# A change to a kernel

A Trainium2 kernel in raw Bass. Each change is traced through the code before it is run; then its result is given, and at the end why.

## The inputs

From the reference program:

~~~python
kernel_name = 'mk_seq_preln_d1_jaxref_r4_13ca23'
~~~

The reference program's inputs, by name, type and shape:

~~~text
L0_attn_x: float32 [8, 512, 256]
L0_attn_wq: float32 [256, 256]
L0_attn_wk: float32 [256, 256]
L0_attn_wv: float32 [256, 256]
L0_attn_wo: float32 [256, 256]
L0_attn_wg1: float32 [256, 128]
L0_attn_wg2: float32 [128, 256]
L0_attn_norm_w: float32 [256]
L0_ffn_centroids: float32 [8, 256]
L0_ffn_ln_g: float32 [8, 256]
L0_ffn_ln_b: float32 [8, 256]
L0_ffn_w1: float32 [8, 1024, 256]
L0_ffn_b1: float32 [8, 1024]
L0_ffn_w2: float32 [8, 256, 1024]
L0_ffn_b2: float32 [8, 256]
~~~

## The kernel

This version passes the check below. Parts that the changes do not touch are left out, as marked.

~~~python
from contextlib import ExitStack
from collections import namedtuple
import numpy as np
import concourse.bass as bass
from concourse import mybir
ALU = mybir.AluOpType
ACT = mybir.ActivationFunctionType
F32 = mybir.dt.float32
BF16 = mybir.dt.bfloat16
F32R = mybir.dt.float32r
I32 = mybir.dt.int32
U8 = mybir.dt.uint8
AX_X = mybir.AxisListType.X
P = 128
EPS = 1e-5
Step = namedtuple("Step", "half par of")
def before(s, n):
    v = s.par - n
    return Step(s.half + v // s.of, v % s.of, s.of)
def number(s):
    return s.half * s.of + s.par
def need(eng, sem, per, s, k):
    base = per * s.par + k + 1
    if not isinstance(s.half, int):
        eng.wait_ge(sem, s.half * (s.of * per) + base)
    elif s.of * per * s.half + base > 1:
        eng.wait_ge(sem, s.of * per * s.half + base)
def start_at_one(eng, sems):
    for s in sems:
        eng.sem_inc(s, 1)
def build_program(nc, x, wq, wk, wv, wo, wg1, wg2, norm_w, centroids_t, ln_g, ln_b, w1_t, b1, w2_t, b2, out):
    NSEQ, T, D = x.shape
    G1 = wg1.shape[1]
    E = b2.shape[0]
    F = w1_t.shape[1] // (E * (D // P))
    TJ = T // P
    DC = D // P
    H = D // P
    NCH = H * TJ
    FC = F // P
    N = NSEQ * T
    NT = N // P
    TILES = NT + E - 1
    TS = TILES + 1
    LEVELS = 7
    HALF = P // 2
# ... lines 47 to 49 left out
    SLOTS = 4
    PAIRS = NCH // 2
    LAST = (TILES - 1) // SLOTS
    assert D == 2 * P and T == 4 * P and G1 == P and NSEQ % 2 == 0 and E == 8
    rows = nc.dram_tensor("routed_rows", (N, RW), F32, kind="Internal").ap()
    ctx = ExitStack()
    with ctx:
        def sb(name, shape, dt):
            return ctx.enter_context(nc.sbuf_tensor(name, shape, dt))
        def sem(name):
# ... lines 60 to 66 stand in the diff
            def __init__(self, at, end):
                self.at, self.end = at, end
            def take(self, n):
                self.at += n
                assert self.at <= self.end, (self.at, self.end)
                return arena[:, self.at - n:self.at]
            def take_rounded(self, name, n):
                self.take(n)
                return nc.alloc_sbuf_tensor_at(name, [P, n], F32R, offset=arena_at + 4 * (self.at - n))[:, :]
# ... lines 76 to 94 left out
        lay = Layout(PHASE1_AB, ARENA)
# ... lines 96 to 98 left out
        x1 = lay.take(TJ * D)
        xn2 = lay.take(TJ * D)
        xn2_t = lay.take(DC * T)
        row_sb = lay.take(TJ * RW + 4)[:, 0:TJ * RW]
        wo_sb = lay.take(DC * D)
# ... lines 104 to 119 stand in the diff
        is_max = lay2.take(WIDE)
        first = lay2.take(NT)
        onehot = lay2.take(WIDE)
        count_e = lay2.take(WIDE)
        cum_e = lay2.take(WIDE)
        place = is_max
        slot = lay2.take(NT)
        slot_i = lay2.take(NT).bitcast(I32)
        hi_i = lay2.take(NT).bitcast(I32)
        lo_i = lay2.take(NT).bitcast(I32)
        hi_f = lay2.take(NT)
        lo_f = lay2.take(NT)
        small = lay2.take(12 * E)
        ntile_i = lay2.take(2 * E).bitcast(I32)
        ge_f = lay2.take(TS * E)
        texp_f = lay2.take(TS)
# ... lines 136 to 148 stand in the diff
        b_col = sb("b_col", [P, E * DC], F32)
        b1_col = sb("b1_col", [P, E * FC], F32)
# ... lines 151 to 157 stand in the diff
        take_idx = sb("take_idx", [P, TS], I32)
        put_idx = sb("put_idx", [P, TS], I32)
        take_now = sb("take_now", [P, SLOTS], I32)
        put_now = sb("put_now", [P, SLOTS], I32)
        aff_best = sb("aff_best", [P, TJ], F32)
        stat = {n: sb(f"{n}_stat", [P, TJ, 6], F32) for n in "xouz"}
        mom = {n: sb(f"{n}_mom", [P, TJ, 2], F32) for n in "xouz"}
        var_eps = {n: sb(f"{n}_vareps", [P, TJ], F32) for n in "xouz"}
        rstd = {n: sb(f"{n}_rstd", [P, TJ], F32) for n in "xouz"}
        shift = {n: sb(f"{n}_shift", [P, TJ], F32) for n in "xouz"}
        bank_a = [ctx.enter_context(nc.psum_tensor(f"bank_a{i}", [P, 512], F32)) for i in range(2)]
        bank_l = [ctx.enter_context(nc.psum_tensor(f"bank_l{i}", [P, 512], F32)) for i in range(2)]
        bank_b = [ctx.enter_context(nc.psum_tensor(f"bank_b{i}", [P, 512], F32)) for i in range(2)]
        bank_c = [ctx.enter_context(nc.psum_tensor(f"bank_c{i}", [P, 512], F32)) for i in range(2)]
        s_x = [sem(f"x_loaded{i}") for i in range(2)]
        s_xres = sem("xres_loaded")
        s_row_out = sem("rows_stored")
# ... lines 175 to 179 left out
        s_w2 = sem("w2_loaded")
        s_b2 = sem("b2_loaded")
        s_const = sem("constants_ready")
# ... lines 183 to 190 left out
        s_xn = sem("xn_ready")
        s_tp = sem("xn_transposed")
        s_xnt = sem("xnt_ready")
        s_kz = sem("kz_done")
        s_k = sem("k_ready")
        s_f = sem("f_ready")
        s_f0 = sem("decay0_ready")
        s_qz = sem("qz_done")
        s_qs = sem("q_sigmoid_ready")
        s_q = sem("q_ready")
        s_g1z = sem("g1z_done")
        s_g1 = sem("g1_ready")
        s_vz = sem("vz_done")
        s_v = sem("v_ready")
        s_gz = sem("gatez_done")
        s_gate = sem("gate_ready")
# ... lines 207 to 210 left out
        s_at0 = sem("attn_diag_set")
        s_lev = sem("level_scores")
        s_up = sem("level_update")
        s_mix = sem("keys_mixed")
        s_pick = sem("level_picked")
        s_k7 = sem("k_transposed")
        s_kt = sem("k_tok_ready")
# ... lines 218 to 221 left out
        s_on = sem("on_ready")
        s_ot = sem("on_transposed")
        s_ont = sem("ont_ready")
        s_y = sem("proj_done")
        s_x1 = sem("x1_ready")
        s_xn2 = sem("xn2_ready")
        s_t2 = sem("xn2_transposed")
        s_xn2t = sem("xn2t_ready")
        s_affz = sem("aff_done")
        s_best = sem("best_ready")
        s_aff = sem("aff_ready")
        s_alpha = sem("alpha_ready")
        s_base = sem("base_ready")
        s_zn = sem("zn_ready")
# ... lines 236 to 239 left out
        s_idx = sem("indices_ready")
        s_take = sem("take_idx_ready")
        s_rows = [sem(f"rows_gathered{i}") for i in range(SLOTS)]
        s_zt = sem("z_transposed")
# ... lines 244 to 254 stand in the diff
        s_put = sem("put_idx_ready")
        s_out = [sem(f"rows_out{i}") for i in range(SLOTS)]
        s_mask = sem("mask_made")
        def tiles(buf, w=D):
# ... lines 259 to 263 left out
        def halves(ap, l):
            return ap.rearrange("p (n two h) -> p n two h", two=2, h=2 ** l)
# ... lines 266 to 268 left out
        def strided(base, at, *dims):
            return bass.AP(base.tensor, base.offset + at, [list(base.ap[0]), *[list(d) for d in dims]])
        K_EVEN, Q_EVEN, Q_ODD, K_ODD = 0, P, 2 * P, 3 * P
        PAIR = 4 * P
        def keys(buf, h=None):
            n = PAIRS if h is None else PAIRS // H
            return strided(buf, 0 if h is None else h * n * PAIR, [PAIR, n], [K_ODD - K_EVEN, 2], [1, P])
# ... lines 276 to 306 left out
        def need_apart(eng, sem, per, s, k):
            need(eng, sem, per, s, k)
            eng.sem_inc(s_held, 1)
# ... lines 310 to 317 left out
        def expert_of(t):
            if isinstance(t.half, int):
                return tile_expert[0:1, number(t):number(t) + 1]
            return tile_expert[0:1, bass.ds(number(t), 1)]
# ... lines 322 to 345 left out
        def exists(t):
            return not isinstance(t.half, int) or number(t) < TILES
        @block.sync
        def _(sp):
            sp.sem_inc(s_row_out, 16)
# ... lines 351 to 354 left out
            def step(a, b, c, nxt):
                if nxt is not None and b is not None:
                    need_apart(sp, s_xn, TJ, b, TJ)
                    sp.dma_start(tiles(x_sb[nxt.par]), seq_rows(x_t, nxt)).then_inc(s_x[nxt.par], 16)
                if b is not None:
                    need_apart(sp, s_x1, 2, b, 0)
                    sp.dma_start(tiles(x_res), seq_rows(x_t, b)).then_inc(s_xres, 16)
                if c is not None:
                    need_apart(sp, s_zn, TJ, c, TJ)
                    need_apart(sp, s_base, 1, c, 1)
                    need_apart(sp, s_alpha, 1, c, 1)
                    sp.dma_start(seq_rows(rows_t, c), tiles(row_sb, RW)).then_inc(s_row_out, 16)
                if a is None and b is not None:
                    need(sp, s_o, 2, b, 2)
                    need(sp, s_og, 2, b, 2)
                    for e in range(E):
                        w = slice(e * FC * D, (e + 1) * FC * D)
                        sp.dma_start(w2_sb[:, w], w2_t[:, w]).then_inc(s_w2, 16)
            pipeline(sp, step)
            need(sp, s_y, 2, Step(NSEQ // 2 - 1, 1, 2), 2)
            sp.wait_ge(s_row_out, 16 * NSEQ + 16)
            sp.dma_start(b2_sb, b2.rearrange("e f -> (e f)").partition_broadcast(P)).then_inc(s_b2, 16)
        @block.gpsimd
        def _(pool):
            start_at_one(pool, [*s_ve.values(), *s_rstd.values(), s_tree, s_qk, s_q0, s_base, s_take, s_put])
            made = 0
            def own(ins):
                nonlocal made
                made += 1
                ins.then_inc(s_setup, 1)
                pool.wait_ge(s_setup, made)
            own(pool.memset(ident[:, :], 0.0))
            own(pool.affine_select(out=ident[:, :], in_=ident[:, :], compare_op=ALU.not_equal, fill=1.0, base=0,
                                   pattern=[[-1, P]], channel_multiplier=1))
            pool.memset(minus_half[:, :], -0.5)
# ... lines 390 to 399 stand in the diff
                for side in range(2):
                    pool.wait_ge(s_setup, made + 1 + side * 2 * LEVELS)
                    for l in range(LEVELS):
                        h = 2 ** l
                        for odd in range(2):
# ... lines 405 to 407 left out
                            pool.affine_select(out=view, in_=view, compare_op=ALU.is_ge, fill=0.0,
                                               base=(1 + odd) * h - 1 if side else -odd * h,
                                               pattern=[[-sign * 2 * h, HALF // h], [0, h]],
                                               channel_multiplier=sign).then_inc(s_setup, 1)
                pool.wait_ge(s_setup, made + 1 + 4 * LEVELS)
                pool.sem_inc(s_mask, 1)
# ... lines 414 to 418 left out
            def step(a, b, c, nxt):
                if c is not None:
                    need(pool, s_on, TJ, c, 0)
                    norm("o", c)
                if a is not None:
                    dec = decay[a.par]
                    need(pool, s_f0, H, a, H)
                    need(pool, s_state, 5, before(a, 2), 5)
                    for l in range(1, LEVELS + 1):
                        if l > 1:
                            need(pool, s_tree, LEVELS, a, l - 1)
                        two = tree(dec, l - 1).rearrange("p (n two) -> p n two", two=2)
                        pool.tensor_tensor(tree(dec, l), two[:, :, 0], two[:, :, 1], ALU.mult).then_inc(s_tree, 1)
                if c is not None:
                    need(pool, s_xn2, TJ, c, 0)
                    norm("u", c)
                if a is not None:
                    need(pool, s_q, H, a, H)
                    need(pool, s_k, H, a, H)
                    need(pool, s_dz, H, a, 0)
                    pool.tensor_tensor(split_chunks(qk), split_chunks(q_raw), keys(kq[a.par]), ALU.mult).then_inc(s_qk, 1)
                    need(pool, s_o, 2, before(a, 2), 2)
                    pool.tensor_tensor(queries(kq[a.par]), q_raw.rearrange("p (m s) -> p m s", s=2 * P),
                                       tree(dec, 0).rearrange("p (m s) -> p m s", s=2 * P), ALU.mult).then_inc(s_q0, 1)
                if nxt is not None:
                    need(pool, s_xn, TJ, nxt, 0)
                    norm("x", nxt)
                if c is not None:
                    need(pool, s_zn, TJ, c, 0)
                    norm("z", c)
                    need(pool, s_xn2, TJ, c, TJ)
                    pool.wait_ge(s_row_out, number(c) * 16 + 16)
                    pool.tensor_tensor(tiles(row_sb, RW)[:, :, D:2 * D], tiles(x1), tiles(xn2), ALU.add).then_inc(s_base, 1)
# ... lines 452 to 457 stand in the diff
                p = t.par
                need(pool, s_yo, 1, before(t, SLOTS), 1)
                pool.tensor_copy(take_now[:, p:p + 1], column(take_idx, t)).then_inc(s_take, 1)
                need_apart(pool, s_take, 1, t, 1)
                pool.indirect_dma_start(out=gathered[p], out_offset=None, in_=rows,
                                        in_offset=bass.IndirectOffsetOnAxis(ap=take_now[:, p:p + 1], axis=0)).then_inc(s_rows[p], 16)
            def scatter(t):
                p = t.par
                if not isinstance(t.half, int) or t.half > 0:
# ... lines 467 to 469 left out
                need_apart(pool, s_yo, 1, t, 1)
                pool.indirect_dma_start(out=out, out_offset=bass.IndirectOffsetOnAxis(ap=put_now[:, p:p + 1], axis=0),
                                        in_=y_out[p], in_offset=None, bounds_check=N - 1, oob_is_err=False).then_inc(s_out[p], 16)
            for p in range(SLOTS):
                gather(Step(0, p, SLOTS))
            def turn(t):
                if exists(before(t, -SLOTS)):
                    gather(before(t, -SLOTS))
                scatter(t)
            rounds(pool, turn)
            for p in range(SLOTS):
# ... lines 481 to 487 stand in the diff
            act.dma_start(wo_sb.rearrange("p (c n) -> p c n", c=DC), wo.rearrange("(c p) n -> p c n", p=P)).then_inc(s_wo_in, 16)
            act.dma_start(norm_col[:, :], norm_w).then_inc(s_wo_in, 16)
            act.dma_start(cent_sb[:, :], centroids_t).then_inc(s_small, 16)
            act.dma_start(g_col[:, :], ln_g).then_inc(s_small, 16)
            act.dma_start(b_col[:, :], ln_b).then_inc(s_small, 16)
            act.dma_start(b1_col[:, :], b1).then_inc(s_small, 16)
            for e in range(E):
                act.dma_start(w1_sb[:, e * DC * F:(e + 1) * DC * F], w1_t[:, e * DC * F:(e + 1) * DC * F]).then_inc(s_w1, 16)
            def copy(dst, src):
                return act.activation(dst, src, ACT.Copy)
            def mix(b, l, h):
                need(act, s_lev, H * LEVELS, b, H * (l - 1) + h + 1 if l > 0 else 0)
                if l == 0:
                    need(act, s_k, H, b, h + 1)
                for odd in range(2):
                    if l > 0:
                        need(act, s_up, 2 * H * LEVELS, b, 2 * (H * (l - 1) + h) + odd + 1)
                    copy(mixed_to(k_mix[l % 2], h, l, odd), mixed_from(kq[b.par], h, l, odd)).then_inc(s_mix, 1)
            def normed(n, dst, src, s, j, done):
                act.activation(dst, tiles(src)[:, j], ACT.Identity, bias=shift[n][:, j:j + 1],
                               scale=rstd[n][:, j:j + 1]).then_inc(done, 1)
            def x_norm(a):
                need(act, s_shift["x"], 1, a, 1)
                need(act, s_tp, DC, a, 0)
                for j in range(TJ):
                    normed("x", tiles(xn)[:, j], x_sb[a.par], a, j, s_xn)
            def xn_copy(a, i):
# ... lines 515 to 517 left out
                copy(xn_t[:, i * T:(i + 1) * T], bank_a[i][:, :]).then_inc(s_xnt, 1)
            def k_sigmoid(a, h):
                need(act, s_kz, H, a, h + 1)
                if h == 0:
                    need(act, s_k7, 1, before(a, 2), 1)
                act.activation(keys(kq[a.par], h), split_chunks(bank_a[h][:, :]), ACT.Sigmoid).then_inc(s_k, 1)
            def one_minus_k(a, h):
                if h == 0:
                    need(act, s_up, 2 * H * LEVELS, before(a, 2), 2 * H * LEVELS)
                need(act, s_k, H, a, h + 1)
                act.activation(split_chunks(tree(decay[a.par], 0)[:, h * T:(h + 1) * T]), keys(kq[a.par], h), ACT.Copy,
                               bias=1.0, scale=-1.0).then_inc(s_f, 1)
            def q_sigmoid(a, h):
# ... lines 531 to 534 left out
                act.activation(q_raw[:, h * T:(h + 1) * T], bank_a[h][:, :], ACT.Sigmoid).then_inc(s_qs, 1)
# ... lines 536 to 538 left out
            def o_copy(c, i):
# ... lines 540 to 542 left out
                copy(o_t[:, i * T:(i + 1) * T], bank_c[i][:, :]).then_inc(s_ont, 1)
            def g1_copy(a):
                need(act, s_g1z, 1, a, 1)
                copy(g1_t, bank_a[0][:, :]).then_inc(s_g1, 1)
            def k_tok_copies(b):
                need(act, s_k7, 1, b, 1)
                need(act, s_kv, 2, b, 0)
                copy(k_tok[:, 0:512], bank_b[0][:, :]).then_inc(s_kt, 1)
                copy(k_tok[:, 512:768], bank_b[1][:, 0:256]).then_inc(s_kt, 1)
# ... lines 552 to 558 left out
            def xn2_copies(c):
                need(act, s_affz, 1, c, 0)
                for i in range(DC):
                    need(act, s_t2, DC, c, i + 1)
                    copy(xn2_t[:, i * T:(i + 1) * T], bank_c[i][:, :]).then_inc(s_xn2t, 1)
            def v_copy(a, i):
# ... lines 565 to 567 left out
                copy(v_sb[a.par][:, i * 512:(i + 1) * 512], bank_a[1 - i][:, :]).then_inc(s_v, 1)
            def gate_sigmoid(a, i):
# ... lines 570 to 572 left out
                act.activation(gate[a.par][:, i * 512:(i + 1) * 512], bank_a[1 - i][:, :], ACT.Sigmoid).then_inc(s_gate, 1)
            def affinities(c):
                need(act, s_affz, 1, c, 1)
                need(act, s_best, 1, c, 1)
                copy(aff_of(c), bank_c[0][:, 0:TJ * E]).then_inc(s_aff, 1)
                act.activation(tiles(row_sb, RW)[:, :, 2 * D], aff_best[:, :], ACT.Sigmoid).then_inc(s_alpha, 1)
            def zn_norm(c):
                need(act, s_shift["z"], 1, c, 1)
                act.wait_ge(s_row_out, number(c) * 16 + 16)
# ... lines 582 to 624 left out
                of(c, affinities)
            x_norm(Step(0, 0, 2))
            pipeline(act, step)
            act.wait_ge(s_small, 64)
            act.wait_ge(s_idx, 3)
# ... lines 630 to 662 stand in the diff
            start_at_one(pe, [s_tp, s_kz, s_qz, s_g1z, s_vz, s_gz, s_dz, s_lev, s_k7, s_kv, s_o, s_ot, s_y, s_t2, s_affz, s_zt, s_h, s_ye])
            def level(b, l, h):
                buf = kq[b.par]
                if l == 0:
                    need(pe, s_q0, 1, b, 1)
                need(pe, s_mix, 2 * H * LEVELS, b, 2 * (H * l + h + 1))
                need(pe, s_pick, 2 * LEVELS, b, 2 * max(l - 1, 0))
                for m in range(h * PAIRS // H, (h + 1) * PAIRS // H):
                    bank = bank_l[l % 2][:, m * P:(m + 1) * P].rearrange("p (two n h) -> p two n h", two=2, h=2 ** l)
                    ins = pe.matmul(bank, k_mix[l % 2][:, m * P:(m + 1) * P], level_queries(buf, m, l), start=True, stop=True)
                ins.then_inc(s_lev, 1)
            def transposes(a, i):
                need(pe, s_xn, TJ, a, TJ)
                need(pe, s_at0, H, a, 0)
                for j in range(TJ):
                    m = pe.transpose(bank_a[i][:, j * P:(j + 1) * P], tiles(xn)[:, j, i * P:(i + 1) * P], ident[:, :])
# ... lines 679 to 682 left out
            def k_proj(a, h, i):
                need(pe, s_xnt, DC, a, max(h, i) + 1)
                m = channels(wk_sb, D, h, bank_a[h], i)
                if i == DC - 1:
                    m.then_inc(s_kz, 1)
            def q_proj(a, h, i):
                need(pe, s_k, H, a, h + 1)
                m = channels(wq_sb, D, h, bank_a[h], i)
                if i == DC - 1:
                    m.then_inc(s_qz, 1)
            def g1_proj(a):
                need(pe, s_q, H, a, 1)
                for i in range(DC):
                    m = channels(wg1_sb, G1, 0, bank_a[0], i)
                m.then_inc(s_g1z, 1)
            def v_proj(a, half):
                if half == 0:
                    need(pe, s_q, H, a, 2)
                else:
                    need(pe, s_g1, 1, a, 1)
                for j in range(2):
                    for i in range(DC):
                        t0 = i * T + (2 * half + j) * P
# ... lines 706 to 708 left out
            def gate_proj(a, half):
                need(pe, s_g1, 1, a, 1)
                need(pe, s_v, 2, a, half + 1)
                for j in range(2):
                    t0 = (2 * half + j) * P
                    m = pe.matmul(bank_a[1 - half][:, j * D:(j + 1) * D], g1_t[:, t0:t0 + P], wg2_sb[:, :], start=True, stop=True)
                m.then_inc(s_gz, 1)
            def diagonal(a, h):
                need(pe, s_qk, 1, a, 1)
                need(pe, s_gate, 2, a, h + 1)
                pe.matmul(bank_a[1 - h][:, :], ones[:, :], qk[:, h * T:(h + 1) * T], start=True, stop=True).then_inc(s_dz, 1)
# ... lines 720 to 740 left out
            def outputs(b, half, between=None):
                need(pe, s_pick, 2 * LEVELS, b, 2 * LEVELS)
                need(pe, s_state, 5, b, 5)
                for c in (2 * half, 2 * half + 1):
                    for h in range(H):
                        dst = bank_b[half][:, c % 2 * D + h * P:c % 2 * D + (h + 1) * P]
                        t0 = h * T + c * P
# ... lines 748 to 767 left out
            def out_proj(c, half, j):
                need(pe, s_ont, DC, c, DC)
                for i in range(DC):
                    t0 = i * T + (2 * half + j) * P
# ... lines 772 to 790 left out
            def step(a, b, c, nxt):
# ... lines 792 to 830 left out
                if a is None:
# ... lines 832 to 840 left out
                if b is not None:
                    outputs(b, 0, None if c is None else lambda n: affinity(c, n))
                of(a, diagonal, 1)
                of(b, outputs, 1)
            pe.wait_ge(s_const, 1)
            pe.wait_ge(s_wqk, 32)
            pe.wait_ge(s_wvg, 48)
            pe.wait_ge(s_wo, DC)
# ... lines 849 to 855 stand in the diff
                for t in range(g * NT // 4, (g + 1) * NT // 4):
                    m = pe.matmul(bank_b[1][:, 0:3 * TS], lo_hot[:, t * P:(t + 1) * P], hi_hot[:, t * 3 * TS:(t + 1) * 3 * TS],
                                  start=(t == 0), stop=(t == NT - 1))
            m.then_inc(s_inv, 1)
            def z_transposes(t):
                p = t.par
                pe.wait_ge(s_rows[p], t.half * 16 + 16)
                need(pe, s_xl, DC, t, 0)
                for i in range(DC):
# ... lines 865 to 892 stand in the diff
            z_transposes(Step(0, 0, SLOTS))
            z_transposes(Step(0, 1, SLOTS))
            up(Step(0, 0, SLOTS))
            pe.wait_ge(s_w2, 16 * E)
            def turn(t):
                if exists(before(t, -1)):
                    up(before(t, -1))
                if exists(before(t, -2)):
                    z_transposes(before(t, -2))
                down(t)
            rounds(pe, turn)
# ... lines 904 to 910 stand in the diff
            def moments(n, s):
                for j in range(TJ):
                    need_apart(dve, s_stat[n], TJ, s, j + 1)
                    dve.bn_aggr(mom[n][:, j, :], stat[n][:, j, :]).then_inc(s_mom[n], 1)
            def stats(n, src, s):
                sums(n, src, range(TJ))
# ... lines 917 to 921 left out
            def x_stats(a):
                dve.wait_ge(s_x[a.par], a.half * 16 + 16)
                stats("x", x_sb[a.par], a)
            def update(b, l, h):
                need(dve, s_lev, H * LEVELS, b, H * l + h + 1)
                if l > 0:
                    need(dve, s_tree, LEVELS, b, l)
                    need(dve, s_up, 2 * H * LEVELS, b, 2 * (H * (l - 1) + h + 1))
                for second in range(2):
                    half = updated(kq[b.par], h, l, second)
                    dve.tensor_tensor(half, half, factor(decay[b.par], h, l, second), ALU.mult).then_inc(s_up, 1)
            def pick(b, l):
                if l == 0:
                    need_apart(dve, s_at0, H, b, H)
                else:
                    need_apart(dve, s_pick, 2 * LEVELS, b, 2 * l)
                for odd in range(2):
                    m0 = (2 * l + odd) * PAIRS * HALF
                    mask = masks[:, m0:m0 + PAIRS * HALF].rearrange("p (m n h) -> p m n h", m=PAIRS, h=2 ** l)
                    scores = bank_l[l % 2][:, :].rearrange("p (m two s) -> p m two s", m=PAIRS, two=2)[:, :, odd, :]
                    dve.copy_predicated(picked(attn_t[b.par], l, odd), mask, scores.rearrange("p m (n h) -> p m n h", h=2 ** l)).then_inc(s_pick, 1)
            def attn_diagonal(a, h):
                need(dve, s_o, 2, before(a, 2), 2)
                need(dve, s_dz, H, a, h + 1)
                dve.tensor_tensor(attn_t[a.par][:, h * T:(h + 1) * T].rearrange("p (n t) -> p n t", t=P),
                                  bank_a[1 - h][:, :].rearrange("p (n t) -> p n t", t=P),
                                  ident[:, :].unsqueeze(1).broadcast_to([P, TJ, P]), ALU.mult).then_inc(s_at0, 1)
            def largest(c):
                need(dve, s_affz, 1, c, 1)
                need(dve, s_alpha, 1, c, 0)
                dve.tensor_reduce(aff_best[:, :], bank_c[0][:, 0:TJ * E].rearrange("p (j e) -> p j e", e=E), AX_X,
                                  ALU.max).then_inc(s_best, 1)
            def decays(a, h):
                need(dve, s_f, H, a, h + 1)
                f = tree(decay[a.par], 0)[:, h * T:(h + 1) * T]
                dve.scalar_tensor_tensor(out=f, in0=f, scalar=0.5, in1=f, op0=ALU.is_equal,
                                         op1=ALU.subtract).then_inc(s_f0, 1)
# ... lines 959 to 962 left out
            def residual(c, half):
                need(dve, s_y, 2, c, half + 1)
                if half == 0:
                    dve.wait_ge(s_xres, number(c) * 16 + 16)
                    need(dve, s_base, 1, c, 0)
                w = slice(half * 512, half * 512 + 512)
                dve.tensor_tensor(x1[:, w], bank_c[half][:, :], x_res[:, w], ALU.add).then_inc(s_x1, 1)
            def states(b):
                need(dve, s_kv, 2, b, 1)
                f7 = tree(decay[b.par], LEVELS)
                dve.tensor_copy(state[:, 0:D], bank_b[0][:, 0:D]).then_inc(s_state, 1)
# ... lines 974 to 1070 left out
            dve.tensor_copy(masks[:, :].rearrange("p (l m s) -> p l m s", m=PAIRS, s=HALF),
                            mask_f.rearrange("p (l s) -> p l s", s=HALF).unsqueeze(2).broadcast_to([P, 2 * LEVELS, PAIRS, HALF])).then_inc(s_mask, 1)
# ... lines 1073 to 1075 left out
            def own(ins):
                nonlocal done
                done += 1
                ins.then_inc(s_r, 1)
                dve.wait_ge(s_r, done)
# ... lines 1081 to 1086 left out
            dve.wait_ge(s_aff, NSEQ + 1)
            dve.wait_ge(s_zn, TJ * NSEQ + 1)
            dve.wait_ge(s_base, NSEQ + 1)
            own(dve.tensor_reduce(aff_max, te(aff[:, :]), AX_X, ALU.max))
            own(dve.tensor_tensor(te(is_max), te(aff[:, :]), over_e(aff_max), ALU.is_equal))
            own(dve.scalar_tensor_tensor(out=te(is_max), in0=te(is_max), scalar=-float(E), in1=over_t(iota_e[:, :]),
                                         op0=ALU.mult, op1=ALU.add))
            own(dve.tensor_reduce(first, te(is_max), AX_X, ALU.min))
            own(dve.scalar_tensor_tensor(out=te(onehot), in0=over_t(iota_e[:, :]), scalar=-float(E), in1=over_e(first),
                                         op0=ALU.add, op1=ALU.is_equal))
            dve.wait_ge(s_rank, 1)
            own(dve.tensor_copy(count_e.rearrange("p (e t) -> p t e", e=E), te(bank_a[1][:, 0:WIDE])))
            own(dve.tensor_tensor_scan(out=cum_e, data0=ones_wide(), data1=count_e, initial=0.0, op0=ALU.mult, op1=ALU.add))
# ... lines 1100 to 1106 left out
            own(dve.tensor_copy(upto, cum_e.rearrange("p (e t) -> p e t", e=E)[:, :, NT - 1]))
            own(dve.tensor_reduce(n_e, count_e.rearrange("p (e t) -> p e t", e=E), AX_X, ALU.add))
            own(dve.tensor_tensor(prior, upto, n_e, ALU.subtract))
            own(dve.tensor_scalar(n_up, n_e, float(P - 1), None, ALU.add))
            own(dve.tensor_copy(ntile_i[:, 0:E], n_up))
            own(dve.tensor_scalar(ntile_i[:, E:2 * E], ntile_i[:, 0:E], 7, None, ALU.arith_shift_right))
            own(dve.tensor_copy(nt_e, ntile_i[:, E:2 * E]))
            own(dve.tensor_tensor_scan(out=t_upto, data0=ones[:, 0:E], data1=nt_e, initial=0.0, op0=ALU.mult, op1=ALU.add))
            own(dve.tensor_tensor(off, t_upto, nt_e, ALU.subtract))
            own(dve.scalar_tensor_tensor(out=off, in0=off, scalar=float(P), in1=prior, op0=ALU.mult, op1=ALU.subtract))
            own(dve.tensor_tensor(cum_e, cum_e, count_e, ALU.subtract))
            own(dve.tensor_tensor(te(place), te(bank_a[0][:, 0:WIDE]), cum_e.rearrange("p (e t) -> p t e", e=E), ALU.add))
            own(dve.tensor_tensor(te(place), te(place), over_t(off), ALU.add))
            own(dve.tensor_tensor(place, place, onehot, ALU.mult))
            own(dve.tensor_reduce(slot, te(place), AX_X, ALU.add))
            own(dve.tensor_copy(slot_i, slot))
            own(dve.tensor_scalar(hi_i, slot_i, 7, None, ALU.arith_shift_right))
            own(dve.tensor_scalar(lo_i, slot_i, P - 1, None, ALU.bitwise_and))
            own(dve.tensor_copy(hi_f, hi_i))
            own(dve.tensor_copy(lo_f, lo_i))
            hot = hi_hot.rearrange("p (t k s) -> p t k s", k=3, s=TS)
            wide = [P, NT, TS]
            dve.tensor_tensor(hot[:, :, 0, :], iota_t[:, :].unsqueeze(1).broadcast_to(wide), hi_f.unsqueeze(2).broadcast_to(wide),
                              ALU.is_equal).then_inc(s_hot, 1)
            dve.wait_ge(s_hot, 1)
# ... lines 1132 to 1141 stand in the diff
                                  t_upto[:, 0:E - 1].unsqueeze(1).broadcast_to([P, TS, E - 1]), ALU.is_ge))
            own(dve.tensor_reduce(texp_f, ge_f[:, 0:TS * (E - 1)].rearrange("p (s e) -> p s e", e=E - 1), AX_X, ALU.add))
            dve.tensor_copy(tile_expert[:, :], texp_f).then_inc(s_idx, 1)
            dve.wait_ge(s_inv, 1)
            own(dve.tensor_copy(slot_f[:, 0:3 * TS], bank_b[1][:, 0:3 * TS]))
            own(dve.scalar_tensor_tensor(out=slot_f[:, 3 * TS:4 * TS], in0=slot_f[:, 2 * TS:3 * TS], scalar=float(P),
                                         in1=slot_f[:, TS:2 * TS], op0=ALU.mult, op1=ALU.add))
            own(dve.tensor_scalar(slot_f[:, 0:TS], slot_f[:, 0:TS], -float(SKIP), float(SKIP), ALU.mult, ALU.add))
            dve.tensor_copy(take_idx[:, :], slot_f[:, 3 * TS:4 * TS]).then_inc(s_idx, 1)
            dve.tensor_tensor(put_idx[:, :], slot_f[:, 0:TS], slot_f[:, 3 * TS:4 * TS], ALU.add).then_inc(s_idx, 1)
            dve.wait_ge(s_idx, 3)
# ... lines 1153 to 1177 stand in the diff
                need(dve, s_ye, 1, t, 1)
                need(dve, s_yo, 1, t, 0)
                dve.tensor_tensor(y_sb, bank_c[p % 2][:, 0:D], b2_sb[:, bass.ds(e * D, D)], ALU.add).then_inc(s_yb, 1)
                need(dve, s_yb, 1, t, 1)
                if not isinstance(t.half, int) or t.half > 0:
                    dve.wait_ge(s_out[p], t.half * 16)
# ... lines 1184 to 1205 stand in the diff
    def columns(a):
        n, d = a.shape
        return a.reshape(n, d // P, P).transpose(2, 0, 1).reshape(P, -1)
    def odd_reversed(a):
# ... lines 1210 to 1212 left out
    E, F, D = g["ffn_w1"].shape
    arrays = {
# ... lines 1215 to 1218 left out
        "w1": g["ffn_w1"].reshape(E, F, D // P, P).transpose(3, 0, 2, 1).reshape(P, -1),
        "b1": columns(g["ffn_b1"]),
        "w2": g["ffn_w2"].reshape(E, D, F // P, P).transpose(3, 0, 2, 1).reshape(P, -1),
# ... lines 1222 to 1231 left out
~~~

## The check

Each version is built for the chip and then run in the instruction-level simulator with its race detector on. The run must end, and the outputs must be finite and agree with the reference within bounds. A version can fail by a data race, a semaphore race, a deadlock, NaN or inf, wrong values, a read of memory that it has not written, or a refusal by the build. The simulator fills memory that was never written with NaN and refuses most reads of bytes that still belong to an earlier tile.

## Change 1, to the kernel above

~~~diff
--- before.py
+++ after.py
@@ -60,7 +60,7 @@
             return ctx.enter_context(nc.semaphore(name))
         w1_sb = sb("w1_sb", [P, E * DC * F], F32)
         PHASE1_AB = 24576
-        ARENA = 33408
+        ARENA = 33808
         arena_at = nc.sbuf_base
         arena = sb("arena", [P, ARENA], F32)
         class Layout:
@@ -104,16 +104,14 @@
         mask_f = xn2[:, 0:LEVELS * 2 * HALF]
         lay3 = Layout(0, PHASE1_AB)
         w2_sb = lay3.take(E * FC * D)
-        w1_high = [lay3.take_rounded(f"w1_high{i}", DC * F) for i in range(2)]
-        w1_low = [lay3.take_rounded(f"w1_low{i}", DC * F) for i in range(2)]
+        w2_high = [lay3.take_rounded(f"w2_high{i}", FC * D) for i in range(2)]
+        w2_low = [lay3.take_rounded(f"w2_low{i}", FC * D) for i in range(2)]
         lay3 = Layout(PHASE1_AB, ARENA)
         gathered = [lay3.take(RW + 3)[:, 0:RW] for _ in range(SLOTS)]
-        xl_t = lay3.take(DC * P)
-        xl_high = [lay3.take_rounded(f"xl_high{i}", DC * P) for i in range(2)]
-        xl_low = [lay3.take_rounded(f"xl_low{i}", DC * P) for i in range(2)]
         h_sb = lay3.take(F)
-        h_t = lay3.take(F)
-        y_sb = lay3.take(D)
+        h_high = lay3.take_rounded("h_high", F)
+        h_low = lay3.take_rounded("h_low", F)
+        w1_now = lay3.take(DC * F)
         lay2 = Layout(PHASE1_AB, ARENA)
         WIDE = NT * E
         aff_max = lay2.take(NT)
@@ -136,13 +134,17 @@
         slot_f = lay2.take(4 * TS)
         lo_hot = lay2.take(NT * P // 2).bitcast(BF16)
         hi_hot = lay2.take(NT * 3 * TS // 2).bitcast(BF16)
+        iota_r = lay2.take(P)
         k_mix = [sb(f"k_mix{i}", [P, PAIRS * P], F32)[:, :] for i in range(2)]
-        y_out = [k_mix[i // 2][:, i % 2 * D:(i % 2 + 1) * D] for i in range(SLOTS)]
         b2_sb = Layout(max(lay2.at, lay3.at), ARENA).take(E * D)
         ident = sb("ident", [P, P], F32)
         ones = sb("ones", [P, P], F32)
-        below = sb("below", [P, P], F32)
         masks = sb("masks", [P, LEVELS * NCH * HALF], U8)
+        y_out = [k_mix[i // 2][:, i % 2 * D:(i % 2 + 1) * D] for i in range(SLOTS)]
+        over_masks = masks[:, :].bitcast(F32)
+        xl_t = [over_masks[:, i * DC * P:(i + 1) * DC * P] for i in range(2)]
+        y_sb = over_masks[:, 2 * DC * P:2 * DC * P + D]
+        below = over_masks[:, 2 * DC * P + D:2 * DC * P + D + P]
         norm_col = sb("norm_col", [P, DC], F32)
         cent_sb = sb("cent_sb", [P, DC * E], F32)
         g_col = sb("g_col", [P, E * DC], F32)
@@ -151,7 +153,6 @@
         aff = sb("aff", [P, NT * E], F32)
         iota_e = sb("iota_e", [P, E], F32)
         iota_t = sb("iota_t", [P, TS], F32)
-        iota_r = sb("iota_r", [P, P], F32)
         iota_p = sb("iota_p", [P, 1], F32)
         minus_half = sb("minus_half", [P, TJ], F32)
         tile_expert = sb("tile_expert", [P, TS], I32)
@@ -244,11 +245,11 @@
         s_xl = sem("xl_ready")
         s_h = sem("h_done")
         s_hb = sem("h_biased")
-        s_wh = sem("w1_high_ready")
-        s_wl = sem("w1_low_ready")
-        s_xh = sem("xl_high_ready")
-        s_xlow = sem("xl_low_ready")
-        s_hr = sem("h_relu")
+        s_now = sem("w1_now_ready")
+        s_wh = sem("w2_high_ready")
+        s_wl = sem("w2_low_ready")
+        s_hl = sem("h_low_ready")
+        s_hr = sem("h_high_ready")
         s_ye = sem("y_done")
         s_yb = sem("y_biased")
         s_yo = sem("y_ready")
@@ -390,10 +391,7 @@
             own(pool.memset(ones[:, :], 1.0))
             pool.iota(iota_e[:, :], pattern=[[1, E]], base=0, channel_multiplier=0, allow_small_or_imprecise_dtypes=True)
             pool.iota(iota_t[:, :], pattern=[[1, TS]], base=0, channel_multiplier=0, allow_small_or_imprecise_dtypes=True)
-            pool.iota(iota_r[:, :], pattern=[[1, P]], base=0, channel_multiplier=0, allow_small_or_imprecise_dtypes=True)
             own(pool.iota(iota_p[:, :], pattern=[[0, 1]], base=0, channel_multiplier=1, allow_small_or_imprecise_dtypes=True))
-            own(pool.affine_select(out=below[:, :], in_=ones[:, :], compare_op=ALU.is_gt, fill=0.0, base=0,
-                                   pattern=[[1, P]], channel_multiplier=-1))
             pool.sem_inc(s_const, 1)
             def make_masks():
                 pool.memset(mask_f, 1.0).then_inc(s_setup, 1)
@@ -452,6 +450,12 @@
             norm("x", Step(0, 0, 2))
             make_masks()
             pipeline(pool, step)
+            pool.wait_ge(s_aff, NSEQ + 1)
+            made += 1 + 4 * LEVELS
+            own(pool.iota(iota_r, pattern=[[1, P]], base=0, channel_multiplier=0, allow_small_or_imprecise_dtypes=True))
+            own(pool.affine_select(out=below, in_=ones[:, :], compare_op=ALU.is_gt, fill=0.0, base=0,
+                                   pattern=[[1, P]], channel_multiplier=-1))
+            pool.sem_inc(s_const, 1)
             pool.wait_ge(s_row_out, 16 * NSEQ + 16)
             pool.wait_ge(s_idx, 3)
             def gather(t):
@@ -481,7 +485,7 @@
                 pool.wait_ge(s_out[p], 16 * ((TILES - p + SLOTS - 1) // SLOTS))
         @block.scalar
         def _(act):
-            start_at_one(act, [s_mix, s_xn, s_f, s_on, s_xnt, s_k, s_qs, s_g1, s_v, s_gate, s_kt, s_ont, s_xn2, s_xn2t, s_aff, s_alpha, s_zn, s_xl, s_wh, s_xh, s_hr])
+            start_at_one(act, [s_mix, s_xn, s_f, s_on, s_xnt, s_k, s_qs, s_g1, s_v, s_gate, s_kt, s_ont, s_xn2, s_xn2t, s_aff, s_alpha, s_zn, s_xl, s_now, s_wh, s_hr])
             act.dma_start(wg1_sb.rearrange("p (c n) -> p c n", c=DC), wg1.rearrange("(c p) n -> p c n", p=P)).then_inc(s_wvg, 16)
             act.dma_start(wv_sb.rearrange("p (c n) -> p c n", c=DC), wv.rearrange("(c p) n -> p c n", p=P)).then_inc(s_wvg, 16)
             act.dma_start(wg2_sb, wg2).then_inc(s_wvg, 16)
@@ -630,33 +634,52 @@
             def gains(t):
                 e = act.value_load(expert_of(t), min_val=0, max_val=E - 1)
                 need(act, s_zt, 1, t, 1)
-                need(act, s_xlow, 1, t, 0)
-                for i in range(DC):
-                    act.activation(xl_t[:, i * P:(i + 1) * P], bank_b[0][:, i * P:(i + 1) * P], ACT.Identity,
-                                   bias=b_col[:, bass.ds(e * DC + i, 1)], scale=g_col[:, bass.ds(e * DC + i, 1)]).then_inc(s_xl, 1)
-                need(act, s_xl, DC, t, DC)
-                need(act, s_h, 2, before(t, 2), 2)
-                copy(xl_high[t.par % 2], xl_t).then_inc(s_xh, 1)
-            def weights(t):
-                e = act.value_load(expert_of(t), min_val=0, max_val=E - 1)
                 need(act, s_h, 2, before(t, 2), 2)
                 for i in range(DC):
-                    copy(w1_high[t.par % 2][:, i * F:(i + 1) * F], w1_sb[:, bass.ds(e * (DC * F) + i * F, F)]).then_inc(s_wh, 1)
+                    act.activation(xl_t[t.par % 2][:, i * P:(i + 1) * P], bank_b[0][:, i * P:(i + 1) * P], ACT.Identity,
+                                   bias=b_col[:, bass.ds(e * DC + i, 1)], scale=g_col[:, bass.ds(e * DC + i, 1)]).then_inc(s_xl, 1)
+            def copy_w1(t, n):
+                e = act.value_load(expert_of(t), min_val=0, max_val=E - 1)
+                need(act, s_h, 2, before(t, 1), n + 1)
+                w = slice(n * F // 2, (n + 1) * F // 2)
+                src = w1_sb[:, bass.ds(e * (DC * F), DC * F)].rearrange("p (c f) -> p c f", c=DC)
+                copy(w1_now.rearrange("p (c f) -> p c f", c=DC)[:, :, w], src[:, :, w]).then_inc(s_now, 1)
+            def high_w2(t, n):
+                e = act.value_load(expert_of(t), min_val=0, max_val=E - 1)
+                need(act, s_ye, 1, before(t, 2), 1)
+                w = FC * D // 2
+                copy(w2_high[t.par % 2][:, n * w:(n + 1) * w], w2_sb[:, bass.ds(e * (FC * D) + n * w, w)]).then_inc(s_wh, 1)
             def relu(t):
                 need(act, s_ye, 1, t, 0)
                 for i in range(2):
                     need(act, s_hb, 2, t, i + 1)
                     w = slice(i * F // 2, (i + 1) * F // 2)
-                    act.activation(h_t[:, w], h_sb[:, w], ACT.Relu).then_inc(s_hr, 1)
+                    act.activation(h_high[:, w], h_sb[:, w], ACT.Relu).then_inc(s_hr, 1)
             def turn(t):
                 relu(t)
-                if exists(before(t, -2)):
-                    weights(before(t, -2))
-                    gains(before(t, -2))
+                one = before(t, -1) if exists(before(t, -1)) else None
+                two = before(t, -2) if exists(before(t, -2)) else None
+                if one is not None:
+                    high_w2(one, 0)
+                if two is not None:
+                    copy_w1(two, 0)
+                if one is not None:
+                    high_w2(one, 1)
+                if two is not None:
+                    gains(two)
+                    copy_w1(two, 1)
             act.wait_ge(s_w1, 16 * E)
-            for i in range(2):
-                weights(Step(0, i, SLOTS))
-                gains(Step(0, i, SLOTS))
+            act.wait_ge(s_w2, 16 * E)
+            act.wait_ge(s_row_out, 16 * NSEQ + 16)
+            t0, t1 = Step(0, 0, SLOTS), Step(0, 1, SLOTS)
+            for n in range(2):
+                copy_w1(t0, n)
+            gains(t0)
+            gains(t1)
+            for n in range(2):
+                high_w2(t0, n)
+            for n in range(2):
+                copy_w1(t1, n)
             rounds(act, turn)
         @block.tensor
         def _(pe):
@@ -849,7 +872,8 @@
             pe.wait_ge(s_small, 64)
             pipeline(pe, step)
             pe.wait_ge(s_r, 5)
-            pe.matmul(bank_a[0][:, 0:WIDE], below[:, :], onehot, start=True, stop=True)
+            pe.wait_ge(s_const, 2)
+            pe.matmul(bank_a[0][:, 0:WIDE], below, onehot, start=True, stop=True)
             pe.matmul(bank_a[1][:, 0:WIDE], ones[:, :], onehot, start=True, stop=True).then_inc(s_rank, 1)
             for g in range(4):
                 pe.wait_ge(s_hot, g + 4)
@@ -865,28 +889,28 @@
                     m = pe.transpose(bank_b[0][:, i * P:(i + 1) * P], gathered[p][:, i * P:(i + 1) * P], ident[:, :])
                 m.then_inc(s_zt, 1)
             def up(t):
-                need(pe, s_xh, 1, t, 1)
-                need(pe, s_wh, DC, t, DC)
-                need(pe, s_xlow, 1, t, 1)
-                need(pe, s_wl, DC, t, DC)
+                need(pe, s_xl, DC, t, DC)
                 need(pe, s_hb, 2, t, 0)
-                p = t.par % 2
                 for k in range(FC):
+                    if k % 4 == 0:
+                        need(pe, s_now, 2, t, k // 4 + 1)
                     for i in range(DC):
-                        for w, xl in ((w1_low, xl_high), (w1_high, xl_low), (w1_high, xl_high)):
-                            m = pe.matmul(bank_a[k // 4][:, k % 4 * P:(k % 4 + 1) * P], w[p][:, i * F + k * P:i * F + (k + 1) * P],
-                                          xl[p][:, i * P:(i + 1) * P], start=(i == 0 and w is w1_low),
-                                          stop=(i == DC - 1 and xl is xl_high and w is w1_high))
+                        m = pe.matmul(bank_a[k // 4][:, k % 4 * P:(k % 4 + 1) * P], w1_now[:, i * F + k * P:i * F + (k + 1) * P],
+                                      xl_t[t.par % 2][:, i * P:(i + 1) * P], start=(i == 0), stop=(i == DC - 1))
                     if k % 4 == 3:
                         m.then_inc(s_h, 1)
             def down(t):
-                e = pe.value_load(expert_of(t), min_val=0, max_val=E - 1)
+                p = t.par % 2
                 need(pe, s_yb, 1, before(t, 2), 1)
                 for k in range(FC):
                     if k % 4 == 0:
                         need(pe, s_hr, 2, t, k // 4 + 1)
-                    m = pe.matmul(bank_c[t.par % 2][:, 0:D], h_t[:, k * P:(k + 1) * P],
-                                  w2_sb[:, bass.ds(e * (FC * D) + k * D, D)], start=(k == 0), stop=(k == FC - 1))
+                        need(pe, s_hl, 2, t, k // 4 + 1)
+                        need(pe, s_wh, 2, t, k // 4 + 1)
+                        need(pe, s_wl, 2, t, k // 4 + 1)
+                    for n, (h, w) in enumerate(((h_low, w2_high), (h_high, w2_low), (h_high, w2_high))):
+                        m = pe.matmul(bank_c[p][:, 0:D], h[:, k * P:(k + 1) * P], w[p][:, k * D:(k + 1) * D],
+                                      start=(k == 0 and n == 0), stop=(k == FC - 1 and n == 2))
                 m.then_inc(s_ye, 1)
             pe.wait_ge(s_idx, 3)
             pe.wait_ge(s_w1, 16 * E)
@@ -904,7 +928,7 @@
         @block.vector
         def _(dve):
             start_at_one(dve, [*s_stat.values(), *s_mom.values(), *s_shift.values(), s_f0, s_q, s_up, s_pick, s_state, s_og,
-                               s_x1, s_at0, s_best, s_hb, s_wl, s_xlow, s_yb, s_yo])
+                               s_x1, s_at0, s_best, s_hb, s_wl, s_hl, s_yb, s_yo])
             def sums(n, src, js):
                 for j in js:
                     dve.bn_stats(stat[n][:, j, :], tiles(src)[:, j]).then_inc(s_stat[n], 1)
@@ -1132,10 +1156,11 @@
             dve.tensor_scalar(hot[:, :, 1, :], hot[:, :, 0, :], iota_p[:, 0:1], None, ALU.mult).then_inc(s_hot, 1)
             dve.tensor_tensor(hot[:, :, 2, :], hot[:, :, 0, :], iota_t[:, 0:NT].unsqueeze(2).broadcast_to(wide),
                               ALU.mult).then_inc(s_hot, 1)
+            dve.wait_ge(s_const, 2)
             lo3 = lo_hot.rearrange("p (t r) -> p t r", r=P)
             for g in range(4):
                 n = NT // 4
-                dve.tensor_tensor(lo3[:, g * n:(g + 1) * n], iota_r[:, :].unsqueeze(1).broadcast_to([P, n, P]),
+                dve.tensor_tensor(lo3[:, g * n:(g + 1) * n], iota_r.unsqueeze(1).broadcast_to([P, n, P]),
                                   lo_f[:, g * n:(g + 1) * n].unsqueeze(2).broadcast_to([P, n, P]), ALU.is_equal).then_inc(s_hot, 1)
             own(dve.tensor_tensor(ge_f[:, 0:TS * (E - 1)].rearrange("p (s e) -> p s e", e=E - 1),
                                   iota_t[:, :].unsqueeze(2).broadcast_to([P, TS, E - 1]),
@@ -1153,25 +1178,25 @@
             dve.wait_ge(s_b2, 16)
             def bias_h(t, n):
                 e = dve.value_load(expert_of(t), min_val=0, max_val=E - 1)
-                if n == 0:
-                    need(dve, s_hr, 2, t, 0)
+                need(dve, s_hl, 2, t, 0)
                 need(dve, s_h, 2, t, n + 1)
                 b = b1_col[:, bass.ds(e * FC + n * FC // 2, FC // 2)]
                 dve.tensor_tensor(h_sb[:, n * 512:(n + 1) * 512].rearrange("p (k t) -> p k t", t=P),
                                   bank_a[n][:, :].rearrange("p (k t) -> p k t", t=P),
                                   b.unsqueeze(2).broadcast_to([P, FC // 2, P]), ALU.add).then_inc(s_hb, 1)
-            def low_weights(t, i):
+            def low_h(t):
+                for n in range(2):
+                    need(dve, s_hr, 2, t, n + 1)
+                    w = slice(n * F // 2, (n + 1) * F // 2)
+                    dve.scalar_tensor_tensor(out=h_low[:, w], in0=h_sb[:, w], scalar=0.0, in1=h_high[:, w],
+                                             op0=ALU.max, op1=ALU.subtract).then_inc(s_hl, 1)
+            def low_w2(t, n):
                 e = dve.value_load(expert_of(t), min_val=0, max_val=E - 1)
-                if i == 0:
-                    need(dve, s_h, 2, before(t, 2), 2)
-                need(dve, s_wh, DC, t, i + 1)
-                w = slice(i * F, (i + 1) * F)
-                dve.tensor_tensor(w1_low[t.par % 2][:, w], w1_sb[:, bass.ds(e * (DC * F) + i * F, F)], w1_high[t.par % 2][:, w],
-                                  ALU.subtract).then_inc(s_wl, 1)
-            def low_x(t):
-                need(dve, s_h, 2, before(t, 2), 2)
-                need(dve, s_xh, 1, t, 1)
-                dve.tensor_tensor(xl_low[t.par % 2], xl_t, xl_high[t.par % 2], ALU.subtract).then_inc(s_xlow, 1)
+                need(dve, s_ye, 1, before(t, 2), 1)
+                need(dve, s_wh, 2, t, n + 1)
+                w = FC * D // 2
+                dve.tensor_tensor(w2_low[t.par % 2][:, n * w:(n + 1) * w], w2_sb[:, bass.ds(e * (FC * D) + n * w, w)],
+                                  w2_high[t.par % 2][:, n * w:(n + 1) * w], ALU.subtract).then_inc(s_wl, 1)
             def finish(t):
                 p = t.par
                 e = dve.value_load(expert_of(t), min_val=0, max_val=E - 1)
@@ -1184,22 +1209,22 @@
                 dve.scalar_tensor_tensor(out=y_out[p], in0=y_sb, scalar=gathered[p][:, 2 * D:2 * D + 1],
                                          in1=gathered[p][:, D:2 * D], op0=ALU.mult, op1=ALU.add).then_inc(s_yo, 1)
             def turn(t):
-                ahead = before(t, -2) if exists(before(t, -2)) else None
-                for n in range(2):
-                    if exists(before(t, -1)):
-                        bias_h(before(t, -1), n)
-                    if ahead is not None:
-                        low_weights(ahead, n)
-                if ahead is not None:
-                    low_x(ahead)
-                finish(t)
-            for p in range(2):
-                for i in range(DC):
-                    low_weights(Step(0, p, SLOTS), i)
-                low_x(Step(0, p, SLOTS))
+                one = before(t, -1) if exists(before(t, -1)) else None
+                low_h(t)
+                if one is not None:
+                    bias_h(one, 0)
+                if not isinstance(t.half, int) or number(t) > 0:
+                    finish(before(t, 1))
+                if one is not None:
+                    bias_h(one, 1)
+                    for n in range(2):
+                        low_w2(one, n)
             for n in range(2):
                 bias_h(Step(0, 0, SLOTS), n)
+            for n in range(2):
+                low_w2(Step(0, 0, SLOTS), n)
             rounds(dve, turn)
+            finish(Step(LAST, (TILES - 1) % SLOTS, SLOTS))
 def kernel(**inputs):
     import concourse.bacc as bacc
     from concourse.bass_utils import run_bass_kernel_spmd
~~~

### Trace

1. Hunks in order.
- `ARENA` 33408 to 33808.
- `lay3`: the w1 high/low pairs become `w2_high/w2_low`; the xl buffers, `h_t` and `y_sb` leave; `h_high`, `h_low`, `w1_now` enter.
- `iota_r` moves to the end of `lay2`. `xl_t[2]`, `y_sb`, `below` become F32 views of `masks`.
- Semaphores `s_now`, `s_hl` are new; `s_wh`, `s_wl`, `s_hr` change meaning; `s_xh`, `s_xlow` go.
- Pool makes `iota_r` and `below` after its pipeline, with a second `s_const`.
- Act: `gains`, `copy_w1`, `high_w2`, `relu`, new order, added waits on `s_w2` and `s_row_out`.
- PE: `up` is plain F32; `down` takes three rounded products.
- DVE: waits `s_const` 2, then `low_h`, `low_w2`, and `finish` one turn late.

2. Sizes. With FC = 8 (two halves of four blocks), F = 1024, DC = 2. Low `lay3`: w2_sb 16384 + 2·2048 + 2·2048 = 24576 floats, exactly `PHASE1_AB`. High `lay3`: taking RW = 513, gathered 4·516 = 2064, then h_sb, h_high, h_low 3072, w1_now 2048, total 7184. `b2_sb` takes 2048 more: 9232, and 33808 − 24576 = 9232. With NSEQ = 8 (NT 32, TS 40) `lay2` ends at 6008, so `lay3.at` is the maximum. The masks hold 7·8·64 = 3584 bytes = 896 floats; the views need 512 + 256 + 128 = 896. All fit exactly.

3. Total SBUF. At NSEQ = 8 the bytes are: w1_sb 65536, arena 135232, k_mix 4096, ident and ones 1024, masks 3584, together 209472. The small tensors (aff 1024, stat 384, b1_col 256, the index tables and so on) add about 2.9 KB, giving about 212400. The Trainium skill's SBUF page gives about 208 KiB usable, about 212800. The change adds 1600 bytes of arena and removes 1024 for `below` and `iota_r`, so it grows 576. About 0.4 KB is left, less with padding of small tensors. Any builder constants are not printed, so this stays a small residual risk.

4. `below` over masks: could a `pick` still read them? Pool does `pool.wait_ge(s_aff, NSEQ + 1)`. `s_aff` starts at 1 and `affinities(c)` adds one per sequence, each after `s_affz`, after attention outputs that require `need(pe, s_pick, 2 * LEVELS, b, 2 * LEVELS)`. All picks are done. `xl_t` is written by Act after `act.wait_ge(s_idx, 3)`, which is later still; `y_sb` is written by DVE, the mask reader, after its own `dve.wait_ge(s_aff, NSEQ + 1)`. PE reads `below` after `pe.wait_ge(s_const, 2)`.

5. The count in `own`. `make_masks` adds one memset plus 2·7·2 = 28 selects, 29 = `1 + 4 * LEVELS`, so `made += 1 + 4 * LEVELS` restores the count, and the next `own` waits for exactly its own increment. Removing the early selects lowers `made`, but `make_masks` uses the same variable. The second `pool.sem_inc(s_const, 1)` follows that wait, so it marks completion. It depends on the sequences only, so PE and DVE waiting for 2 close no cycle.

6. `iota_r` lies at arena offsets 5880 to 6008 past `PHASE1_AB`. Which phase-1 buffer is there depends on lines 96 to 98, left out. If it is `xn2_t`, its last reader is the affinity product, ended before `s_aff`. Storage of `row_sb` is only waited for afterwards, so an overlap with it would matter; the printed lines do not show one. Three further takes of 1024 floats would put `row_sb` at 6144, beyond it.

7. `w1_now` (5136 to 7184) covers the tail of `hi_hot` and `iota_r`. Act writes it after `s_idx` 3. DVE raises that after `dve.wait_ge(s_inv, 1)`, which follows PE's last read of `hi_hot`, and after its own reads of `iota_r`. Possible `row_sb` bytes are covered by Act's new `s_row_out` wait. `h_sb`, `h_high`, `h_low` over `lo_hot`/`hi_hot` have the same order. `b2_sb` moves, but SP loads it after the last `s_y` and all row stores, so wo_sb and row_sb are free. DVE reads w2_sb without a wait of its own on `s_w2`, but only after `s_wh`, which Act raises after that wait.

8. First trips. Act: copy_w1(0,0): `before` gives half −1, par 3, value −8 + 6 + 0 + 2 = 0, no wait; (0,1) gives 1, no wait. gains(0), gains(1) need `s_zt`; PE runs z(0), z(1), and z(1) needs only gains(0). high_w2(0) has value 0, no wait. copy_w1(1,n) needs `s_h` ≥ n + 2, supplied by up(0), whose `s_xl` ≥ 3 and `s_now` ≥ 2 then 3 are already coming. DVE bias_h(0) follows `s_h`; low_w2(0) follows `s_wh`. No wait is stranded.

9. Middle turn t, for a cycle.
- PE: up(t+1) needs hb(t), xl(t+1), now(t+1), all from the other engines' turn t−1; z(t+2) needs xl(t+1); down(t) needs hr, hl of turn t, wh, wl of turn t−1, and yb(t−2), which late `finish` gives in DVE turn t−1.
- Act: relu(t) needs down(t−1) and hb(t); high_w2(t+1) needs down(t−1); copy_w1(t+2,n) needs half n of up(t+1); gains(t+2) needs z(t+2) and up(t).
- DVE: low_h(t) needs hr(t); bias_h(t+1) needs up(t+1); finish(t−1) needs down(t−1); low_w2(t+1) needs wh(t+1).
No demand points to a later turn. Pool's gather(t+4) waits for yo(t), now in DVE turn t+1, while that turn needs rows only up to t+3, which an earlier gather provides.

10. Overwrites. Could relu(t) overwrite h_high still read by low_h(t−1)? `s_ye` for down(t−1) followed `s_hl`, so no. Could bias_h(t+1) overwrite h_sb early? `need(dve, s_hl, 2, t, 0)` requires both low_h(t), which themselves waited for relu. w2_high/w2_low of the same parity wait for down(t−2), which had waited for `s_wl`. xl_t of the same parity waits for up(t−2). bank_a: up waits `s_hb` for both halves, so PE and DVE do not meet in a bank, the collision the Trainium skill's PSUM page warns of. bank_c alternates and waits `s_yb`.

11. Legality and values. `down` opens once at k = 0, n = 0 and closes at k = 7, n = 2, one group per bank, as the PSUM page asks of `first_mm`. Both operands are F32R, written by an activation or a DVE operation into F32R tensors. Moving width is 256, within one bank. h_low = max(h,0) − h_high, w2_low = w2 − w2_high; only low×low is dropped. `up` is full F32.

12. Last trip: TILES = 39, the last tile is Step(9,2). `turn` finishes tile 37, and `finish(Step(LAST, (TILES - 1) % SLOTS, SLOTS))` does 38. At tile 0 `number(t) > 0` skips if half 0 is static; `rounds` is left out, though the `isinstance` tests in `scatter` and `finish` are written for a static first half. For a dynamic half i, `finish` of par 3 waits for (i−1)·16, the right earlier scatter.

13. No fault was established. The riskiest new access is Act's `w1_now` over `hi_hot`, `iota_r` and rows, closed by `act.wait_ge(s_idx, 3)` and the `s_row_out` wait. What remains is the tight space and the unprinted phase-1 layout. The forecast is a pass.

Verdict before the run: it passes the check (chance of passing: 81 in 100).

### Result

The version passed the check.

## Why change 1 passed

A near version failed with a data race:

~~~text
RaceCondition: Single-core race (core 0)
WRITE(arena) without proper synchronization with prior op READ(arena) that updates rows_stored to 144, but this WRITE only waited on rows_stored >= 128. The prior op is SDMA packets on HWDGE queue of SP (qSPDynamicHW) engines 0,1,2,3,4,5,6,7,8,9,10,11,12,13,14,15 (#33 on engine 0).
Prior Instruction I-210 :  SP DMACopy out=[dt.float32@routed_rows_set+1838592:[[513, 128], [65664, 4], [1, 513]]] in=[dt.float32@arena_set+30720:[[33808, 128], [513, 4], [1, 513]]] queue=qSPDynamicHW mode=Copy oob_is_err=True cce_op=AluOpType.bypass single_packet=False ant_dge_precooked=True  update:S[rows_stored]+=16
[cut]
~~~

From that version to this one:

~~~diff
--- before.py
+++ after.py
@@ -671,4 +671,5 @@
             act.wait_ge(s_w1, 16 * E)
             act.wait_ge(s_w2, 16 * E)
+            act.wait_ge(s_row_out, 16 * NSEQ + 16)
             t0, t1 = Step(0, 0, SLOTS), Step(0, 1, SLOTS)
             for n in range(2):
~~~

The weakest place is Act's new `w1_now`. In floats past `PHASE1_AB`, `w1_now` spans 5136 to 7184. The message puts SP's store source at arena 30720; 30720 − 24576 = 6144, where `row_sb` starts, and 4·513 floats end at 8196. So 6144 to 7184 is shared.

`act.wait_ge(s_row_out, 16 * NSEQ + 16)` keeps it right. The store offset 1838592 = 7·512·513 is the eighth sequence, so NSEQ is 8 and the wait is 144. Without it Act's highest wait is the one in `zn_norm`, `number(c) * 16 + 16` = 128 for sequence 7, exactly the message's "only waited on rows_stored >= 128". `s_idx` 3 does not help: DVE waits for `s_aff`, `s_zn` and `s_base`, which precede the store, not its completion. The writer is cut from the message; it is likely `copy_w1(t0, 0)`, whose second block, 6160 to 6672, lies in `row_sb`.

In the earlier kernel Act's `lay3` targets ended at 5392 and `y_sb` at 5648, below `row_sb`; `b2_sb` reached it, but SP waited for 144 first. The rule comes from the message, and the Trainium skill's DMA page agrees: only the full semaphore count shows that a DMA is done.

The trace in hindsight. Step 7 decided it: possible `row_sb` bytes under `w1_now` are covered by "Act's new `s_row_out` wait". 

Steps 6 and 12 rested partly on left-out lines: the phase-1 layout, and `rounds`. The message settles NSEQ = 8 and `row_sb` at 6144, so `iota_r`, 5880 to 6008, lies in `xn2_t`, as step 6 supposed. The pass shows that the build found space and that the turn order ends in the simulator. Behaviour on a chip: not run.

To carry over. When a buffer written by one engine moves over memory that a DMA still reads, check that the writer waits for that DMA's last full completion count; a chain through the DMA's inputs does not order the write after it.
